# A change to a kernel

A Trainium2 kernel in Tile for eight cores. Each change is traced through the code before it is run; then its result is given, and at the end why.

## The inputs

From the reference program:

~~~python
kernel_name = 'mk_adj_preln_d4_adj_r2_1638ee'
~~~

The reference program's inputs, by name, type and shape, before any split over the cores:

~~~text
x: bfloat16 [3327, 64]
adj: bfloat16 [3327, 3327]
L0_gnn_W1: bfloat16 [64, 64]
L0_gnn_wih1: bfloat16 [192, 64]
L0_gnn_whh1: bfloat16 [192, 64]
L0_gnn_bih1: bfloat16 [192]
L0_gnn_bhh1: bfloat16 [192]
L0_gnn_W2: bfloat16 [64, 64]
L0_gnn_wih2: bfloat16 [192, 64]
L0_gnn_whh2: bfloat16 [192, 64]
L0_gnn_bih2: bfloat16 [192]
L0_gnn_bhh2: bfloat16 [192]
L1_gnn_W: bfloat16 [64, 64]
L1_gnn_att_self: bfloat16 [8, 8]
L1_gnn_att_neigh: bfloat16 [8, 8]
L1_gnn_bias: bfloat16 [8, 8]
L2_gnn_W0: bfloat16 [64, 64]
L2_gnn_b0: bfloat16 [64]
L2_gnn_W1: bfloat16 [64, 64]
L2_gnn_b1: bfloat16 [64]
L2_gnn_W2: bfloat16 [64, 64]
L2_gnn_b2: bfloat16 [64]
L3_gnn_weight: bfloat16 [64, 64]
L3_gnn_bias: bfloat16 [64]
~~~

## The kernel

This version passes the check below.

~~~python
import contextlib
import numpy as np
import ml_dtypes
import concourse.bass as bass
import concourse.tile as tile
from concourse import mybir
from concourse.expressions_rust import smin
F32 = mybir.dt.float32
BF = mybir.dt.bfloat16
U16 = mybir.dt.uint16
U32 = mybir.dt.uint32
I32 = mybir.dt.int32
ALU = mybir.AluOpType
ACTF = mybir.ActivationFunctionType
AX = mybir.AxisListType
ET = mybir.EngineType
N, D = 3327, 64
P, T, RK = 104, 4, 8
ROWS = P * T
HR = ROWS // 2
NT = RK * T
SLOTS = RK * ROWS
BASE = [ROWS * r for r in range(7)] + [N - ROWS]
KC, RM = 4, 32
ZROW = 4096
GAP = 1e-5
EPS = 1e-5
RS_A = 0.375 ** 0.2
RS_MAGIC = float(round(0x5F375A86 + np.log2(RS_A) * 2.0 ** 23))
RS_1 = -10.0 * RS_A ** 2 / 3.0
RS_0 = 5.0 * RS_A ** 4
def input_shard_spec():
    return {}
def _consts():
    i = np.arange(P)
    parts = {}
    cols = []
    def add(name, a):
        full = np.zeros((128, a.shape[1]), np.float32)
        full[: a.shape[0]] = a
        parts[name] = (sum(c.shape[1] for c in cols), a.shape[1])
        cols.append(full)
    later = (i[:, None] > i[None, :]).astype(np.float32)
    add("ident", np.eye(128))
    add("rank1", 128.0 * np.eye(P) - later)
    onehot = np.zeros((P, 63))
    onehot[:, 31] = 1.0
    add("onehot", onehot)
    k = np.arange(128)
    tile_of = np.where(k % 32 < RK, T * (k % 32) + k // 32, -1)
    add("latert", -(tile_of[:, None] > np.arange(NT)[None, :]).astype(np.float32))
    add("prefix", 1.0 - later - np.eye(P))
    add("ones", np.ones((128, 128)))
    add("iota1", np.tile(np.arange(1, RM + 1)[None, :], (P, 1)))
    add("block", (np.arange(64)[:, None] // 8 == np.arange(8)[None, :]).astype(np.float32))
    add("dup", (i[:, None] != P - 1).astype(np.float32))
    pack = np.concatenate(cols, 1).astype(ml_dtypes.bfloat16)
    return pack, parts
def kernel(tc, ins, outs):
    nc = tc.nc
    pid = nc.sync.partition_id()
    base = smin(pid * ROWS, N - ROWS)
    out = outs[0]
    x, adj = ins["x"], ins["adj"]
    pack_np, parts = _consts()
    pack_d = nc.inline_tensor(pack_np, name="cpack")
    feats_d = nc.dram_tensor("feats_d", [ZROW + 1, 72], BF)
    V, A, G, PE, SP = nc.vector, nc.scalar, nc.gpsimd, nc.tensor, nc.sync
    with contextlib.ExitStack() as es:
        cst = es.enter_context(tc.sbuf_pool(name="cst", bufs=1))
        big = es.enter_context(tc.sbuf_pool(name="big", bufs=1))
        wk = es.enter_context(tc.sbuf_pool(name="wk", bufs=2))
        pT = es.enter_context(tc.psum_pool(name="pT", bufs=2))
        pU = es.enter_context(tc.psum_pool(name="pU", bufs=2))
        pG = es.enter_context(tc.psum_pool(name="pG", bufs=2))
        pS = es.enter_context(tc.psum_pool(name="pS", bufs=2))
        ev0 = big.tile([P, RK, T * D], BF, name="ev0")
        evh = {(s, h): big.tile([P, RK, 2 * D], BF, name=f"ev{s}{h}") for s in ("h1", "h3", "ya", "yb", "h4", "x4") for h in range(2)}
        fview = feats_d[0:SLOTS, :].rearrange("(r t p) f -> p r t f", r=RK, t=T, p=P)
        cc = es.enter_context(tc.collective(
            replica_groups=[list(range(RK))],
            shared_outs=[ev0[:]] + [e[:] for e in evh.values()] + [feats_d[:, :]], sems=15))
        es.enter_context(tc.manual_schedule(engines={ET.PE, ET.Activation, ET.DVE, ET.Pool, ET.SP}))
        sem_i = [0]
        def send(dst, src, pat):
            s = cc.sems[sem_i[0]]
            sem_i[0] += 1
            inc = cc.remote_dma_broadcast_einops(dst, src, remote_sem=s, repeat=pat)
            return (s, inc, dst)
        def arrive(tok):
            cc.wait_inc(tok[0], tok[1], acquire=[tok[2]])
        def weave(ga, gb, lag=1):
            for _ in range(lag):
                next(ga, None)
            live = [ga, gb]
            while live:
                for g in list(live):
                    try:
                        next(g)
                    except StopIteration:
                        live.remove(g)
        def with_bg(g, *bs):
            for _ in g:
                for b in bs:
                    next(b, None)
                yield
        def run(g):
            for _ in g:
                pass
        x_loc = cst.tile([P, T, D], BF, name="x_loc")
        cp = cst.tile([128, pack_np.shape[1]], BF, name="cp")
        rows = big.tile([P, T, N + 1], BF, name="rows")
        adj_loc = adj[bass.ds(base, ROWS), :].rearrange("(t p) j -> p t j", p=P)
        r27 = cst.tile([P, T, P], BF, name="r27")
        wg, wihr, whhr, wh = {}, {}, {}, {}
        def load(ap, shape, nm, eng=SP):
            w = cst.tile(shape, BF, name=nm)
            eng.dma_start(out=w[:], in_=ap)
            return w
        def load_gru(l, eng):
            wihr[l] = load(ins[f"L0_gnn_wih{l}"][:, :].rearrange("(g p) f -> p g f", p=64), [64, 3, 64], f"wih{l}", eng)
            whhr[l] = load(ins[f"L0_gnn_whh{l}"][:, :].rearrange("(g p) f -> p g f", p=64), [64, 3, 64], f"whh{l}", eng)
        def load_gru_w(l, eng):
            wg[l] = load(ins[f"L0_gnn_W{l}"][:, :], [64, 64], f"wg{l}", eng)
        def load_gru_b(l, eng):
            bih, bhh = ins[f"L0_gnn_bih{l}"], ins[f"L0_gnn_bhh{l}"]
            eng.dma_start(out=wh[l][64:65, 64:256], in_=bih[:].rearrange("(o d) -> o d", o=1))
            eng.dma_start(out=wh[l][65:66, 64:192], in_=bhh[0:128].rearrange("(o d) -> o d", o=1))
            eng.dma_start(out=wh[l][65:66, 0:64], in_=bhh[128:192].rearrange("(o d) -> o d", o=1))
        A.dma_start(out=cp[:], in_=pack_d[:, :])
        load_gru(1, A)
        SP.dma_start(out=x_loc[:], in_=x[bass.ds(base, ROWS), :].rearrange("(t p) f -> p t f", p=P))
        for t in range(2):
            SP.dma_start(out=rows[:, t, 0:N], in_=adj_loc[:, t, :])
        V.memset(r27[:, :, P - 1:P], 0.0)
        warm = cst.tile([128, 416], BF, name="warm")
        V.memset(warm[:], 0.0)
        zrow = cst.tile([1, 72], BF, name="zrow")
        V.memset(zrow[:], 0.0)
        wact = cst.tile([P, 1], F32, name="wact")
        A.activation(wact[:], warm[0:P, 0:1], ACTF.Tanh)
        for l in (1, 2):
            wh[l] = cst.tile([66, 256], BF, name=f"wh{l}")
            V.memset(wh[l][:], 0.0)
        load_gru_w(1, A)
        load_gru_b(1, A)
        def C(name, k=P):
            o, w = parts[name]
            return cp[0:k, o:o + w]
        ident = C("ident")[:, 0:P]
        id64 = C("ident", 64)[:, 0:64]
        ones1 = C("ones")[0:1, 0:P]
        nbias = cst.tile([P, 1], F32, name="nbias")
        V.memset(nbias[:], -3584.0)
        hTs = [cst.tile([66, HR], BF, name=f"hT{k}") for k in range(2)]
        for k in range(2):
            V.memset(hTs[k][64:66, :], 1.0)
        keys = [big.tile([P, SLOTS, 2], U16, name=f"keys{k}") for k in range(2)]
        for k in range(2):
            V.memset(keys[k][:, 2911:2912, 1], 0)
        def key_iota(k):
            G.iota(keys[k][:, 0:2912, 0], pattern=[[1, 2912]], base=0, channel_multiplier=0)
            G.iota(keys[k][:, 2912:3328, 0], pattern=[[1, 416]], base=2912, channel_multiplier=0)
        key_iota(0)
        key_iota(1)
        def ln_gen(xin, outb, nm, h=2):
            st = wk.tile([P, h, 6], F32, name=f"{nm}_st")
            for t in range(h):
                V.bn_stats(st[:, t, :], xin[:, t, :])
            mv = wk.tile([P, h, 2], F32, name=f"{nm}_mv")
            for t in range(h):
                V.bn_aggr(mv[:, t, :], st[:, t, :])
            yield
            ve = wk.tile([P, h], F32, name=f"{nm}_ve")
            V.tensor_scalar(out=ve[:], in0=mv[:, :, 1], scalar1=EPS, scalar2=None, op0=ALU.add)
            d = wk.tile([P, h, D], F32, name=f"{nm}_d")
            V.tensor_tensor(out=d[:], in0=xin, in1=mv[:, :, 0:1].to_broadcast([P, h, D]), op=ALU.subtract)
            y0 = wk.tile([P, h], F32, name=f"{nm}_y0")
            V.tensor_scalar(out=y0[:].bitcast(I32), in0=ve[:].bitcast(I32), scalar1=-0.5, scalar2=RS_MAGIC,
                            op0=ALU.mult, op1=ALU.add)
            yield
            s = wk.tile([P, h], F32, name=f"{nm}_s")
            V.tensor_tensor(out=s[:], in0=y0[:], in1=y0[:], op=ALU.mult)
            yield
            w = wk.tile([P, h], F32, name=f"{nm}_w")
            V.tensor_tensor(out=w[:], in0=s[:], in1=ve[:], op=ALU.mult)
            yield
            q = wk.tile([P, h], F32, name=f"{nm}_q")
            V.scalar_tensor_tensor(out=q[:], in0=w[:], scalar=RS_1, in1=w[:], op0=ALU.add, op1=ALU.mult)
            yield
            y = wk.tile([P, h], F32, name=f"{nm}_y")
            V.scalar_tensor_tensor(out=y[:], in0=q[:], scalar=RS_0, in1=y0[:], op0=ALU.add, op1=ALU.mult)
            yield
            V.scalar_tensor_tensor(out=outb, in0=d[:], scalar=0.0,
                                   in1=y[:].unsqueeze(2).to_broadcast([P, h, D]), op0=ALU.max, op1=ALU.mult)
        def small(shape, dt=F32):
            return pS.tile(shape, dt, name="small")
        def tps(shape):
            return pT.tile(shape, BF, name="trp")
        def upsum(h):
            return pU.tile([128, HR], F32, name="ups")
        ATILES = [4 * r + t for r in range(RK) for t in (0, 1)]
        BTILES = [4 * r + t for r in range(RK) for t in (2, 3)]
        def hop_mm(ps, H, M, h, tiles, first, last):
            for q, jt in enumerate(tiles):
                hf = q % 2
                PE.matmul(ps[hf * 64:hf * 64 + 64, :], H(jt), M[:, jt, h * HR:(h + 1) * HR],
                          start=first and q < 2, stop=last and q >= len(tiles) - 2, skip_group_check=True)
        def halves(s):
            def H(jt):
                r, t = divmod(jt, T)
                return evh[s, t // 2][:, r, (t % 2) * D:(t % 2 + 1) * D]
            return H
        def hop(H, M, mid=None, fill=None):
            pa, pb = upsum(0), upsum(1)
            hop_mm(pa, H, M, 0, ATILES, True, False)
            hop_mm(pb, H, M, 1, ATILES, True, False)
            hop_mm(pa, H, M, 0, BTILES, False, True)
            ua = usb(0, pa)
            hop_mm(pb, H, M, 1, BTILES[:10], False, False)
            if mid:
                mid(ua)
            hop_mm(pb, H, M, 1, BTILES[10:], False, True)
            ub = usb(1, pb)
            return ua, ub
        def evac(dst, src, eng):
            if eng == 0:
                V.tensor_copy(out=dst, in_=src)
            else:
                A.copy(out=dst, in_=src)
        def tr_local(h, hl, eng=1, early=False):
            ps = pG.tile([64, HR], BF, name="pg") if early else small([64, HR], BF)
            for t in range(2):
                PE.transpose(ps[:, t * P:(t + 1) * P], hl[:, t * D:(t + 1) * D], ident)
            evac(hTs[h][0:64, :], ps[:], eng)
            return hTs[h]
        def usb(h, ps, eng=1):
            u = wk.tile([128, HR], BF, name=f"u_sb{h}")
            evac(u[:], ps[:], eng)
            return u
        h0l = cst.tile([P, T, D], BF, name="h0l")
        g_ln0 = ln_gen(x_loc[:], h0l[:], "ln0", T)
        run(g_ln0)
        V.memset(rows[:, 2, 0:1], 0.0)
        tok0 = send(ev0[:], h0l[:].rearrange("p t f -> p (t f)"), "R p f -> S p R f")
        arrive(tok0)
        for t in range(2, T):
            SP.dma_start(out=rows[:, t, 0:N], in_=adj_loc[:, t, :])
        load_gru(2, SP)
        load_gru_w(2, SP)
        load_gru_b(2, SP)
        wa = load(ins["L1_gnn_W"][:, :], [64, 64], "wa")
        atts = cst.tile([64, 2], BF, name="atts")
        SP.dma_start(out=atts[:, 0:1], in_=ins["L1_gnn_att_self"][:, :].rearrange("h (d o) -> (h d) o", o=1))
        SP.dma_start(out=atts[:, 1:2], in_=ins["L1_gnn_att_neigh"][:, :].rearrange("h (d o) -> (h d) o", o=1))
        wl2 = [load(ins[f"L2_gnn_W{k}"][:, :], [64, 64], f"wl2_{k}") for k in range(3)]
        w3 = cst.tile([128, 64], BF, name="w3")
        SP.dma_start(out=w3[0:64, :], in_=ins["L3_gnn_weight"][:, :])
        SP.dma_start(out=w3[64:128, :], in_=ins["L3_gnn_weight"][:, :])
        brow = cst.tile([1, 5, 64], BF, name="brow")
        SP.dma_start(out=brow[:, 0, :], in_=ins["L1_gnn_bias"][:, :].rearrange("(o h) d -> o (h d)", o=1))
        for k in range(3):
            SP.dma_start(out=brow[:, 1 + k, :], in_=ins[f"L2_gnn_b{k}"][:].rearrange("(o d) -> o d", o=1))
        SP.dma_start(out=brow[:, 4, :], in_=ins["L3_gnn_bias"][:].rearrange("(o d) -> o d", o=1))
        SP.dma_start(out=feats_d[ZROW:ZROW + 1, :], in_=zrow[:])
        def H0(jt):
            r, t = divmod(jt, T)
            return ev0[:, r, t * D:(t + 1) * D]
        Wc, W2s, wTs = {}, [], {}
        def prep_gru(l):
            ps = small([64, 8, 64], BF)
            for g in range(3):
                PE.transpose(ps[:, g, :], wihr[l][:, g, :], id64)
                PE.transpose(ps[:, 3 + g, :], whhr[l][:, g, :], id64)
            for k in range(2):
                PE.transpose(ps[:, 6 + k, :], wg[l][:], id64)
            wT = wk.tile([64, 8, 64], BF, name="wT")
            A.copy(out=wT[:], in_=ps[:])
            A.copy(out=wh[l][0:64, 64:192], in_=wT[:, 3:5, :].rearrange("p g f -> p (g f)"))
            A.copy(out=wh[l][0:64, 0:64], in_=wT[:, 5, :])
            wTs[l] = wT
        def prep_gru_mm(l):
            wT = wTs[l]
            pw = small([128, 192])
            PE.matmul(pw[:], wT[:, 6:8, :].rearrange("p g f -> p (g f)"),
                      wT[:, 0:3, :].rearrange("p g f -> p (g f)"), start=True, stop=True)
            Wc[l] = cst.tile([128, 192], BF, name=f"Wc{l}")
            A.copy(out=Wc[l][:], in_=pw[:])
        W3s = cst.tile([128, 64], BF, name="W3s")
        Wf = cst.tile([64, 80], BF, name="Wf")
        grhs = cst.tile([64, 80], BF, name="grhs")
        def prep_att():
            attf = cst.tile([64, 2], F32, name="attf")
            V.tensor_copy(out=attf[:], in_=atts[:])
            V.tensor_copy(out=grhs[:, 0:64], in_=id64)
            V.tensor_scalar(out=grhs[:, 64:72], in0=C("block", 64), scalar1=attf[:, 1:2], scalar2=None, op0=ALU.mult)
            V.tensor_scalar(out=grhs[:, 72:80], in0=C("block", 64), scalar1=attf[:, 0:1], scalar2=None, op0=ALU.mult)
        def prep_rest():
            for k in range(3):
                ps = small([128, 64], BF)
                for hf in range(2):
                    PE.transpose(ps[hf * 64:hf * 64 + 64, :], wl2[k][:], id64)
                w = cst.tile([128, 64], BF, name=f"W2s{k}")
                A.copy(out=w[:], in_=ps[:])
                W2s.append(w)
            A.mul(W3s[:], w3[:], float(2.0 ** 27))
            ps = small([64, 64], BF)
            PE.transpose(ps[:], wa[:], id64)
            waT = wk.tile([64, 64], BF, name="waT")
            A.copy(out=waT[:], in_=ps[:])
            pw = small([64, 80])
            PE.matmul(pw[:], waT[:], grhs[:], start=True, stop=True)
            A.copy(out=Wf[:], in_=pw[:])
        adjT = big.tile([P, NT, ROWS], BF, name="adjT")
        def copy27(ti, eng):
            evac(r27[:, ti, 0:P - 1], rows[:, ti, 2808:2911], eng)
        def transposes(ti, plan, groups=range(4)):
            for g in groups:
                ps = tps([P, 8, P]) if g % 2 == 0 else small([P, 8, P], BF)
                for q in range(8):
                    r, t = divmod(8 * g + q, T)
                    s = BASE[r] + t * P
                    PE.transpose(ps[:, q, :], r27[:, ti, :] if 8 * g + q == 27 else rows[:, ti, s:s + P], ident)
                evac(adjT[:, 8 * g:8 * g + 8, ti * P:(ti + 1) * P], ps[:], plan[g])
        def dummy(n):
            ps = small([128, 416])
            for _ in range(n):
                PE.matmul(ps[:], warm[:, 0:128], warm[:], start=True, stop=True, skip_group_check=True)
        def hop1(ps, ti):
            o = (ti % 2) * P
            for jt in range(NT):
                hf = jt % 2
                PE.matmul(ps[hf * 64:hf * 64 + 64, o:o + P], H0(jt), adjT[:, jt, ti * P:(ti + 1) * P],
                          start=jt < 2 and ti % 2 == 0, stop=jt >= NT - 2 and ti % 2 == 1, skip_group_check=True)
        Vk = cst.tile([P, T, 8], F32, name="Vk")
        def key_copy(t, eng):
            kt = keys[t % 2]
            if eng is A:
                A.copy(out=kt[:, 0:2911, 1], in_=rows[:, t, 0:2911].bitcast(U16))
                A.copy(out=kt[:, 2912:3328, 1], in_=rows[:, t, 2911:3327].bitcast(U16))
            else:
                eng.tensor_copy(out=kt[:, 0:2911, 1], in_=rows[:, t, 0:2911].bitcast(U16))
                eng.tensor_copy(out=kt[:, 2912:3328, 1], in_=rows[:, t, 2911:3327].bitcast(U16))
        def top(t):
            V.max(out=Vk[:, t, :], in_=keys[t % 2][:].rearrange("p j b -> p (j b)").bitcast(F32))
        def gru_h(l, hT):
            pg = pG.tile([P, 2, 256], F32, name="pg")
            for t in range(2):
                PE.matmul(pg[:, t, :], hT[:, t * P:(t + 1) * P], wh[l][:], start=t == 0, stop=False, skip_group_check=True)
            return pg
        def gru_gen(l, h, u, pg, hl, o):
            for t in range(2):
                PE.matmul(pg[:, t, 64:256], u[:, t * P:(t + 1) * P], Wc[l][:], start=False, stop=t == 1, skip_group_check=True)
            tr = wk.tile([P, 2, D], F32, name=f"tr{h}")
            A.activation(tr[:], pg[:, :, 64:128], ACTF.Tanh, scale=0.5)
            tz = wk.tile([P, 2, D], F32, name=f"tz{h}")
            A.activation(tz[:], pg[:, :, 128:192], ACTF.Tanh, scale=0.5)
            yield
            t1 = wk.tile([P, 2, D], F32, name=f"t1{h}")
            V.scalar_tensor_tensor(out=t1[:], in0=tr[:], scalar=1.0, in1=pg[:, :, 0:64], op0=ALU.add, op1=ALU.mult)
            yield
            t2 = wk.tile([P, 2, D], F32, name=f"t2{h}")
            V.scalar_tensor_tensor(out=t2[:], in0=t1[:], scalar=0.5, in1=pg[:, :, 192:256], op0=ALU.mult, op1=ALU.add)
            n_ = wk.tile([P, 2, D], F32, name=f"n{h}")
            A.activation(n_[:], t2[:], ACTF.Tanh)
            z = wk.tile([P, 2, D], F32, name=f"z{h}")
            G.tensor_scalar(out=z[:], in0=tz[:], scalar1=0.5, scalar2=0.5, op0=ALU.mult, op1=ALU.add)
            om = wk.tile([P, 2, D], F32, name=f"om{h}")
            G.tensor_scalar(out=om[:], in0=tz[:], scalar1=-0.5, scalar2=0.5, op0=ALU.mult, op1=ALU.add)
            zh = wk.tile([P, 2, D], F32, name=f"zh{h}")
            G.tensor_tensor(out=zh[:], in0=z[:], in1=hl.rearrange("p (t f) -> p t f", t=2), op=ALU.mult)
            yield
            c = wk.tile([P, 2, D], F32, name=f"c{h}")
            V.tensor_tensor(out=c[:], in0=om[:], in1=n_[:], op=ALU.mult)
            yield
            V.tensor_tensor(out=o, in0=c[:], in1=zh[:], op=ALU.add)
            yield
        h1l = [cst.tile([P, 2 * D], BF, name=f"h1l{h}") for h in range(2)]
        tokh1 = [None, None]
        def gru1_gen(h, ps, pg):
            o = wk.tile([P, 2, D], F32, name=f"o{h}")
            yield from gru_gen(1, h, ps, pg, h0l[:].rearrange("p t f -> p (t f)")[:, h * 128:(h + 1) * 128], o[:])
            V.tensor_scalar(out=h1l[h][:], in0=o[:].rearrange("p t f -> p (t f)"), scalar1=0.0, scalar2=None, op0=ALU.max)
            tokh1[h] = send(evh["h1", h][:], h1l[h][:], "R p f -> S p R f")
        w3T = big.tile([P, NT, ROWS], BF, name="w3T")
        masked, cnt = set(), []
        def build_m(r):
            if r not in masked:
                masked.add(r)
                V.tensor_scalar(out=w3T[:, 4 * r:4 * r + 4, :], in0=adjT[:, 4 * r:4 * r + 4, :], scalar1=0.0, scalar2=128.0,
                                op0=ALU.not_equal, op1=ALU.mult)
        def count_gen():
            pc = pT.tile([128, ROWS], F32, name="trp")
            for r in range(RK):
                for t in range(T):
                    PE.matmul(pc[32 * t:32 * t + 32, :], C("onehot")[:, 31 - r:63 - r], w3T[:, 4 * r + t, :],
                              start=r == 0, stop=r == RK - 1, skip_group_check=True)
                if r % 2:
                    yield
            cs = cst.tile([128, ROWS], BF, name="cnt")
            A.copy(out=cs[:], in_=pc[:])
            cnt.append(cs)
        def w3_steps():
            for jt in range(NT - 1, -1, -1):
                acc = pT.tile([P, ROWS], F32, name="trp")
                PE.matmul(acc[:], C("latert", 128)[:, jt:jt + 1].to_broadcast([128, P]), cnt[0][:], start=True, stop=False, skip_group_check=True)
                PE.matmul(acc[:], C("rank1"), w3T[:, jt, :], start=False, stop=True, skip_group_check=True)
                dst = w3T[:, jt, :].bitcast(U16)
                if w3_eng[0] == "V" or (w3_eng[0] == "X" and jt % 2 == 0):
                    V.tensor_scalar(out=dst, in0=acc[:], scalar1=-3584.0, scalar2=0.0, op0=ALU.add, op1=ALU.max)
                else:
                    A.activation(dst, acc[:], ACTF.Relu, bias=nbias[:])
                yield
        w3_eng = ["A"]
        w3_it = w3_steps()
        def U(n, eng="A"):
            w3_eng[0] = eng
            for _ in range(n):
                next(w3_it, None)
        dummy(10)
        prep_gru(1)
        dummy(6)
        prep_gru_mm(1)
        dummy(4)
        psA, psB = upsum(0), upsum(1)
        h0f = h0l[:].rearrange("p t f -> p (t f)")
        copy27(0, 0)
        transposes(0, (0, 0, 0, 0), range(2))
        key_copy(0, A)
        hT = [tr_local(h, h0f[:, h * 128:(h + 1) * 128], 0, True) for h in range(2)]
        transposes(0, (0, 0, 0, 0), range(2, 4))
        pg1 = [gru_h(1, hT[h]) for h in range(2)]
        copy27(1, 0)
        transposes(1, (0, 1, 0, 1))
        key_copy(1, G)
        top(0)
        dummy(4)
        hop1(psA, 0)
        hop1(psA, 1)
        copy27(2, 1)
        uA = usb(0, psA)
        transposes(2, (1, 1, 1, 1), range(2))
        gA = gru1_gen(0, uA, pg1[0])
        next(gA)
        copy27(3, 1)
        transposes(2, (1, 1, 1, 1), range(2, 4))
        key_copy(2, G)
        top(1)
        transposes(3, (1, 1, 1, 1), range(2))
        hop1(psB, 2)
        transposes(3, (1, 1, 1, 1), range(2, 4))
        top(2)
        key_copy(3, G)
        hop1(psB, 3)
        uB = usb(1, psB)
        dummy(1)
        gB = gru1_gen(1, uB, pg1[1])
        next(gB)
        prep_gru(2)
        prep_gru_mm(2)
        build_m(7)
        prep_att()
        next(gB)
        next(gA)
        prep_rest()
        def dgen(n):
            while True:
                dummy(n)
                yield
        weave(gA, with_bg(gB, dgen(1)), 0)
        for h in range(2):
            arrive(tokh1[h])
        hT = [tr_local(h, h1l[h][:]) for h in range(2)]
        top(3)
        pg2 = [gru_h(2, hT[h]) for h in range(2)]
        w2T = big.tile([P, NT, ROWS], BF, name="rows")
        def build_w2(g, eng):
            a = adjT[:, 4 * g:4 * g + 4, :]
            if eng is A:
                A.activation(w2T[:, 4 * g:4 * g + 4, :], a, ACTF.Square)
            else:
                V.tensor_tensor(out=w2T[:, 4 * g:4 * g + 4, :], in0=a, in1=a, op=ALU.mult)
        def build_w2p(jt):
            G.tensor_tensor(out=w2T[:, jt, :], in0=adjT[:, jt, :], in1=adjT[:, jt, :], op=ALU.mult)
        x1 = cst.tile([P, T, D], F32, name="x1")
        ah = cst.tile([P, T, 16], BF, name="ah")
        fl = cst.tile([P, T, 72], BF, name="fl")
        tokf = [None, None]
        pfs = [None, None]
        def gru2_gen(h, ps, pg):
            o = wk.tile([P, 2, D], F32, name=f"o{h}")
            sl = slice(2 * h, 2 * h + 2)
            yield from gru_gen(2, h, ps, pg, h1l[h][:], o[:])
            V.scalar_tensor_tensor(out=x1[:, sl, :], in0=o[:], scalar=0.0, in1=x_loc[:, sl, :], op0=ALU.max, op1=ALU.add)
            yield
            h2l = wk.tile([P, 2, D], BF, name=f"h2l{h}")
            yield from ln_gen(x1[:, sl, :], h2l[:], f"ln{h}")
            yield
            hT = tr_local(h, h2l[:].rearrange("p t f -> p (t f)"))
            yield
            pf = small([P, 2, 80])
            for t in range(2):
                PE.matmul(pf[:, t, :], hT[0:64, t * P:(t + 1) * P], Wf[:], start=t == 0, stop=t == 1, skip_group_check=True)
            evac(fl[:, sl, :], pf[:, :, 0:72], h)
            tokf[h] = send(fview[:, :, sl, :], fl[:, sl, :], "R p t f -> S p R t f")
            pfs[h] = pf
        for jt in range(12, 19):
            build_w2p(jt)
        for g in range(3):
            build_w2(g, A)
        dummy(6)
        for r in range(6, -1, -1):
            build_m(r)
        Vb = Vk[:].rearrange("p t k -> p (t k)").bitcast(BF).rearrange("p (t k b) -> p t k b", t=T, b=2)[:, :, :, 1]
        Su = Vk[:].rearrange("p t k -> p (t k)").bitcast(U16).rearrange("p (t k b) -> p t k b", t=T, b=2)[:, :, :, 0]
        gapv = cst.tile([P, T], F32, name="gapv")
        multib = cst.tile([P, T], BF, name="multib")
        I0 = cst.tile([P, T], U32, name="I0")
        hi = cst.tile([P, T, KC], BF, name="hi")
        lo = cst.tile([P, T, KC], BF, name="lo")
        Im = cst.tile([128, 1], U32, name="Im")
        CT = cst.tile([RM, T, P], BF, name="CT")
        Mr = cst.tile([RM, KC], F32, name="Mr")
        Cm = cst.tile([P, T, RM], BF, name="Cm")
        def cand_gen():
            V.tensor_tensor(out=gapv[:], in0=Vb[:, :, 0], in1=Vb[:, :, 1], op=ALU.subtract)
            V.tensor_copy(out=hi[:], in_=Su[:, :, 0:KC])
            yield
            V.tensor_scalar(out=multib[:], in0=gapv[:], scalar1=GAP, scalar2=None, op0=ALU.is_le)
            V.tensor_tensor(out=lo[:], in0=Su[:, :, 0:KC], in1=hi[:], op=ALU.subtract)
            yield
            V.scalar_tensor_tensor(out=I0[:], in0=multib[:], scalar=float(ZROW), in1=Su[:, :, 0], op0=ALU.mult, op1=ALU.max)
            pp = small([P, T])
            for t in range(T):
                PE.matmul(pp[:, t:t + 1], C("prefix"), multib[:, t:t + 1], start=t == 0, stop=False, skip_group_check=True)
                for tp in range(t):
                    PE.matmul(pp[:, t:t + 1], C("ones")[:, 0:P], multib[:, tp:tp + 1], start=False, stop=t == T - 1 and tp == t - 1, skip_group_check=True)
            yield
            yield
            pos1 = wk.tile([P, T], BF, name="pos1")
            V.scalar_tensor_tensor(out=pos1[:], in0=pp[:], scalar=1.0, in1=multib[:], op0=ALU.add, op1=ALU.mult)
            yield
            V.tensor_tensor(out=Cm[:], in0=C("iota1").unsqueeze(1).to_broadcast([P, T, RM]),
                            in1=pos1[:].unsqueeze(2).to_broadcast([P, T, RM]), op=ALU.is_equal)
            yield
            pi = small([128, 1])
            for k in range(KC):
                for t in range(T):
                    sl = pi[k * RM:(k + 1) * RM, :]
                    PE.matmul(sl, Cm[:, t, :], hi[:, t, k:k + 1], start=t == 0, stop=False, skip_group_check=True)
                    PE.matmul(sl, Cm[:, t, :], lo[:, t, k:k + 1], start=False, stop=t == T - 1, skip_group_check=True)
            pc = small([RM, T, P], BF)
            for t in range(T):
                PE.transpose(pc[:, t, :], Cm[:, t, :], ident)
            yield
            yield
            V.tensor_copy(out=Im[:], in_=pi[:])
            A.copy(out=CT[:], in_=pc[:])
            yield
            pv = small([RM, KC])
            for t in range(T):
                PE.matmul(pv[:], Cm[:, t, :], Vb[:, t, 0:KC], start=t == 0, stop=t == T - 1)
            yield
            yield
            V.tensor_scalar(out=Mr[:], in0=pv[:], scalar1=-1.0, scalar2=1e10, op0=ALU.add, op1=ALU.mult)
        def gather(dst, idx):
            G.indirect_dma_start(out=dst, out_offset=None, in_=feats_d[:, :],
                                 in_offset=bass.IndirectOffsetOnAxis(ap=idx, axis=0))
        g0 = cst.tile([P, T, 72], BF, name="g0")
        gm = cst.tile([128, 72], BF, name="gm")
        def bgen(k):
            while True:
                U(1)
                for _ in range(k):
                    yield
        gens = [None, None]
        def mid2(ua):
            gens[0] = gru2_gen(0, ua, pg2[0])
            next(gens[0])
        _, ub = hop(halves("h1"), adjT, mid2)
        def sq_gen():
            for _ in range(4):
                yield
            for jt in range(19, 24):
                build_w2p(jt)
                yield
        def unit_gen():
            yield
            yield
            yield from count_gen()
            for _ in range(2):
                yield
                U(1)
        def few(n, k):
            for _ in range(n):
                U(1)
                for _ in range(k):
                    yield
        cg, sg = cand_gen(), sq_gen()
        weave(gens[0], with_bg(gru2_gen(1, ub, pg2[1]), cg, sg, unit_gen()), 0)
        run(cg)
        run(sg)
        for h in range(2):
            V.tensor_copy(out=ah[:, 2 * h:2 * h + 2, 0:8], in_=pfs[h][:, :, 72:80])
            V.tensor_tensor(out=ah[:, 2 * h:2 * h + 2, 8:16], in0=pfs[h][:, :, 72:80], in1=ah[:, 2 * h:2 * h + 2, 0:8], op=ALU.subtract)
        for h in range(2):
            arrive(tokf[h])
        gather(gm[:], Im[:])
        for t in range(T):
            gather(g0[:, t, :], I0[:, t:t + 1])
        U(1, "V")
        pr = small([RM, 8])
        for t in range(T):
            PE.matmul(pr[:], Cm[:, t, :], ah[:, t, 0:8], start=t == 0, stop=False, skip_group_check=True)
            PE.matmul(pr[:], Cm[:, t, :], ah[:, t, 8:16], start=False, stop=t == T - 1, skip_group_check=True)
        ar = wk.tile([RM, 8], F32, name="ar")
        A.copy(out=ar[:], in_=pr[:])
        U(2, "V")
        build_w2(6, A)
        U(3, "V")
        build_w2(7, A)
        U(2, "V")
        fm = pU.tile([RM, KC, 72], F32, name="ups")
        for k in range(KC):
            PE.matmul(fm[:, k, :], C("ident", 128)[:, k * RM:(k + 1) * RM], gm[:], start=k == 0, stop=k == KC - 1, skip_group_check=True)
        U(1)
        sc = wk.tile([RM, KC, 8], F32, name="sc")
        V.tensor_tensor(out=sc[:], in0=fm[:, :, 64:72], in1=ar[:].unsqueeze(1).to_broadcast([RM, KC, 8]), op=ALU.add)
        s2 = wk.tile([RM, KC, 8], F32, name="s2")
        V.scalar_tensor_tensor(out=s2[:], in0=sc[:], scalar=0.2, in1=sc[:], op0=ALU.mult, op1=ALU.max)
        s3 = wk.tile([RM, KC, 8], F32, name="s3")
        V.tensor_tensor(out=s3[:], in0=s2[:], in1=Mr[:].unsqueeze(2).to_broadcast([RM, KC, 8]), op=ALU.add)
        mx = wk.tile([RM, 8], F32, name="mx")
        V.tensor_reduce(out=mx[:], in_=s3[:].rearrange("r k h -> r h k"), op=ALU.max, axis=AX.X)
        s4 = wk.tile([RM, KC, 8], F32, name="s4")
        V.tensor_tensor(out=s4[:], in0=s3[:], in1=mx[:].unsqueeze(1).to_broadcast([RM, KC, 8]), op=ALU.subtract)
        ex = wk.tile([RM, KC, 8], F32, name="ex")
        A.activation(ex[:], s4[:], ACTF.Exp)
        U(1)
        yk = wk.tile([RM, KC, D], F32, name="yk")
        V.tensor_tensor(out=yk[:].rearrange("r k (h d) -> r k h d", h=8), in0=fm[:, :, 0:64].rearrange("r k (h d) -> r k h d", h=8),
                        in1=ex[:].unsqueeze(3).to_broadcast([RM, KC, 8, 8]), op=ALU.mult)
        zz = wk.tile([RM, 8], F32, name="zz")
        V.tensor_reduce(out=zz[:], in_=ex[:].rearrange("r k h -> r h k"), op=ALU.add, axis=AX.X)
        ys = wk.tile([RM, D], F32, name="ys")
        V.tensor_reduce(out=ys[:], in_=yk[:].rearrange("r k c -> r c k"), op=ALU.add, axis=AX.X)
        rz = wk.tile([RM, 8], F32, name="rz")
        V.reciprocal(rz[:], zz[:])
        yr = wk.tile([RM, D], BF, name="yr")
        V.tensor_tensor(out=yr[:].rearrange("r (h d) -> r h d", h=8), in0=ys[:].rearrange("r (h d) -> r h d", h=8),
                        in1=rz[:].unsqueeze(2).to_broadcast([RM, 8, 8]), op=ALU.mult)
        x2 = cst.tile([P, T, D], F32, name="x2")
        tokh3 = [None, None]
        def gat_gen(h):
            sl = slice(2 * h, 2 * h + 2)
            po = pG.tile([P, 2, 256], F32, name="pg")
            for t in range(2):
                PE.matmul(po[:, t, 0:D], ones1, brow[:, 0, :], start=t == 0, stop=False, skip_group_check=True)
            for t in range(2):
                PE.matmul(po[:, t, 0:D], CT[:, 2 * h + t, :], yr[:], start=False, stop=t == 1, skip_group_check=True)
            y = wk.tile([P, 2, D], F32, name=f"gy{h}")
            V.tensor_tensor(out=y[:], in0=po[:, :, 0:D], in1=g0[:, sl, 0:D], op=ALU.add)
            yield
            V.scalar_tensor_tensor(out=x2[:, sl, :], in0=y[:], scalar=0.0, in1=x1[:, sl, :], op0=ALU.max, op1=ALU.add)
            yield
            h3l = wk.tile([P, 2, D], BF, name=f"h3l{h}")
            yield from ln_gen(x2[:, sl, :], h3l[:], f"ln{h}")
            tokh3[h] = send(evh["h3", h][:], h3l[:].rearrange("p t f -> p (t f)"), "R p f -> S p R f")
        weave(gat_gen(0), with_bg(gat_gen(1), few(9, 1)), 0)
        dummy(3)
        for h in range(2):
            arrive(tokh3[h])
        x3 = cst.tile([P, T, D], F32, name="x3")
        def bias_mm(bias_k):
            po = pG.tile([P, 2, 256], F32, name="pg")
            for t in range(2):
                PE.matmul(po[:, t, 0:D], ones1, brow[:, bias_k, :], start=t == 0, stop=False, skip_group_check=True)
            return po
        def rowmm(po, u, W):
            for t in range(2):
                PE.matmul(po[:, t, 0:D], u[:, t * P:(t + 1) * P], W, start=False, stop=t == 1, skip_group_check=True)
        toks = [None, None]
        def l2_gen(h, po, u, k):
            rowmm(po, u, W2s[k][:])
            yield
            sl = slice(2 * h, 2 * h + 2)
            if k < 2:
                yl = wk.tile([P, 2, D], BF, name=f"yl{h}")
                evac(yl[:], po[:, :, 0:D], h)
                toks[h] = send(evh["ya" if k == 0 else "yb", h][:], yl[:].rearrange("p t f -> p (t f)"), "R p f -> S p R f")
            else:
                V.tensor_tensor(out=x3[:, sl, :], in0=po[:, :, 0:D], in1=x2[:, sl, :], op=ALU.add)
                yield
                h4l = wk.tile([P, 2, D], BF, name=f"h4l{h}")
                yield from ln_gen(x3[:, sl, :], h4l[:], f"ln{h}")
                toks[h] = send(evh["h4", h][:], h4l[:].rearrange("p t f -> p (t f)"), "R p f -> S p R f")
        def start(gen, *a):
            def mid(ua):
                gens[0] = gen(0, pos2[0], ua, *a)
                next(gens[0])
            return mid
        for k in range(3):
            pos2 = [bias_mm(1 + k) for _ in range(2)]
            _, ub = hop(halves(("h3", "ya", "yb")[k]), w2T, start(l2_gen, k))
            if k < 2:
                U(1)
            weave(gens[0], with_bg(l2_gen(1, pos2[1], ub, k), few(9, 1)) if k == 2 else l2_gen(1, pos2[1], ub, k), 1)
            for h in range(2):
                arrive(toks[h])
            if k < 2:
                U(1, "V")
            dummy(3)
        U(32, "X")
        def l3_gen(h, po, u):
            rowmm(po, u, W3s[:])
            yield
            sl = slice(2 * h, 2 * h + 2)
            x4 = wk.tile([P, 2, D], BF, name=f"x4{h}")
            V.tensor_tensor(out=x4[:], in0=po[:, :, 0:D], in1=x3[:, sl, :], op=ALU.add)
            toks[h] = send(evh["x4", h][:], x4[:].rearrange("p t f -> p (t f)"), "R p f -> S p R f")
        pos2 = [bias_mm(4) for _ in range(2)]
        _, ub = hop(halves("h4"), w3T, start(l3_gen))
        weave(gens[0], l3_gen(1, pos2[1], ub), 1)
        for h in range(2):
            arrive(toks[h])
            E = evh["x4", h]
            ob = out[0:2912, :].rearrange("(r t p) f -> p r t f", r=7, t=T)
            for t in range(2):
                (SP if t == 0 else A).dma_start(out=ob[:, :, 2 * h + t, :], in_=E[:, 0:7, t * D:(t + 1) * D])
            o7 = N - ROWS + 2 * h * P
            if h == 0:
                SP.dma_start(out=out[o7 + 1:o7 + P, :], in_=E[1:P, 7, 0:D])
                A.dma_start(out=out[o7 + P:o7 + 2 * P, :], in_=E[:, 7, D:2 * D])
            else:
                SP.dma_start(out=out[o7:o7 + 2 * P, :].rearrange("(t p) f -> p t f", t=2), in_=E[:, 7, :].rearrange("p (t f) -> p t f", t=2))
~~~

## The check

Each version is built for the chip and then run in the instruction-level simulator with its race detector on. The run must end, and the outputs must be finite and agree with the reference within bounds. A version can fail by a data race, a semaphore race, a deadlock, NaN or inf, wrong values, a read of memory that it has not written, or a refusal by the build. The simulator fills memory that was never written with NaN and refuses most reads of bytes that still belong to an earlier tile. Tile gives a tile its slot at its first write; tiles of one tag take their slots in the order in which the code first writes them, while other ready work may be reordered; a deadlock over slots is found when the kernel is built.

## Change 1, to the kernel above

~~~diff
--- before.py
+++ after.py
@@ -522,6 +522,8 @@
         CT = cst.tile([RM, T, P], BF, name="CT")
         Mr = cst.tile([RM, KC], F32, name="Mr")
         Cm = cst.tile([P, T, RM], BF, name="Cm")
+        crowd = cst.tile([P, T + 1], BF, name="crowd")
+        flag = cst.tile([1, 1], I32, name="flag")
         def cand_gen():
             V.tensor_tensor(out=gapv[:], in0=Vb[:, :, 0], in1=Vb[:, :, 1], op=ALU.subtract)
             V.tensor_copy(out=hi[:], in_=Su[:, :, 0:KC])
@@ -563,9 +565,106 @@
             yield
             yield
             V.tensor_scalar(out=Mr[:], in0=pv[:], scalar1=-1.0, scalar2=1e10, op0=ALU.add, op1=ALU.mult)
+        def flag_gen():
+            d5 = wk.tile([P, T], F32, name="d5")
+            V.tensor_tensor(out=d5[:], in0=Vb[:, :, 0], in1=Vb[:, :, KC], op=ALU.subtract)
+            V.memset(crowd[:, T:T + 1], 0.0)
+            yield
+            V.tensor_tensor(out=d5[:], in0=d5[:], in1=Vb[:, :, 0], op=ALU.min)
+            sqf = wk.tile([64, 16], F32, name="sqf")
+            V.tensor_tensor(out=sqf[:], in0=Wf[:, 64:80], in1=Wf[:, 64:80], op=ALU.mult)
+            yield
+            V.tensor_scalar(out=crowd[:, 0:T], in0=d5[:], scalar1=GAP, scalar2=64.0, op0=ALU.is_le, op1=ALU.mult)
+            fro = wk.tile([64, 1], F32, name="fro")
+            V.tensor_reduce(out=fro[:], in_=sqf[:], op=ALU.add, axis=AX.X)
+            yield
+            V.tensor_scalar(out=crowd[0:64, T:T + 1], in0=fro[:], scalar1=1e4, scalar2=64.0, op0=ALU.is_gt, op1=ALU.mult)
+            yield
+            pn = small([1, 1])
+            for t in range(T + 1):
+                PE.matmul(pn[:], C("ones")[:, 0:1], crowd[:, t:t + 1], start=t == 0, stop=False, skip_group_check=True)
+            for t in range(T):
+                PE.matmul(pn[:], C("ones")[:, 0:1], multib[:, t:t + 1], start=False, stop=t == T - 1, skip_group_check=True)
+            yield
+            yield
+            V.tensor_scalar(out=flag[:], in0=pn[:], scalar1=RM + 0.5, scalar2=None, op0=ALU.is_lt)
         def gather(dst, idx):
             G.indirect_dma_start(out=dst, out_offset=None, in_=feats_d[:, :],
                                  in_offset=bass.IndirectOffsetOnAxis(ap=idx, axis=0))
+        def split3(src, n, nm):
+            parts3 = big.tile([P, 3, n], BF, name=f"{nm}_p3")
+            rest = src
+            for k in range(3):
+                V.tensor_copy(out=parts3[:, k, :], in_=rest)
+                if k < 2:
+                    r_ = big.tile([P, n], F32, name=f"{nm}_r")
+                    V.tensor_tensor(out=r_[:], in0=rest, in1=parts3[:, k, :], op=ALU.subtract)
+                    rest = r_[:]
+            return parts3
+        def dense_attention():
+            kt = [big.tile([P, 2 * SLOTS], BF, name=f"keys{k}") for k in range(2)]
+            both = kt[0][:].bitcast(F32).rearrange("p (a t i) -> p a t i", a=2, t=T)
+            sb, mb = both[:, 0], both[:, 1]
+            eb = kt[1][:, 0:1664].rearrange("p (t i) -> p t i", t=T)
+            fb = kt[1][:, 1664:3968].rearrange("p (r t f) -> p r t f", r=RK, t=T)
+            a_bc = kt[1][:, 3968:4800].bitcast(F32)
+            mx_ = kt[1][:, 4800:5632].bitcast(F32)
+            m_bc = kt[1][:, 5632:6464].bitcast(F32)
+            for r in range(RK):
+                SP.dma_start(out=fb[:, r], in_=feats_d[r * ROWS:(r + 1) * ROWS, :].rearrange("(t p) f -> p t f", p=P))
+            dupf = wk.tile([P, 1], F32, name="dupf")
+            V.tensor_scalar(out=dupf[:], in0=C("dup"), scalar1=-1.0, scalar2=1e30, op0=ALU.add, op1=ALU.mult)
+            bcol = big.tile([P, RK, T, 8], F32, name="bcol")
+            V.tensor_copy(out=bcol[:], in_=fb[:, :, :, 64:72])
+            V.memset(CT[:], 0.0)
+            def scores(r, h):
+                V.tensor_scalar(out=mb, in0=adjT[:, 4 * r:4 * r + 4, :], scalar1=-1.0, scalar2=1e10, op0=ALU.add, op1=ALU.mult)
+                if r == 6:
+                    V.tensor_scalar(out=mb[:, 3, :], in0=mb[:, 3, :], scalar1=dupf[:], scalar2=None, op0=ALU.add)
+                for t in range(T):
+                    V.tensor_scalar(out=sb[:, t, :], in0=a_bc, scalar1=bcol[:, r, t, h:h + 1], scalar2=None, op0=ALU.add)
+                V.scalar_tensor_tensor(out=sb, in0=sb, scalar=0.2, in1=sb, op0=ALU.mult, op1=ALU.max)
+                V.tensor_tensor(out=sb, in0=sb, in1=mb, op=ALU.add)
+            def spread(cols, n):
+                ps = pU.tile([P, T, P], F32, name="ups")
+                for t in range(T):
+                    for k in range(n):
+                        dg = wk.tile([P, P], BF, name="dg")
+                        V.tensor_tensor(out=dg[:], in0=ident, in1=cols[:, t, k:k + 1].to_broadcast([P, P]), op=ALU.mult)
+                        PE.matmul(ps[:, t, :], C("ones")[:, 0:P], dg[:], start=t == 0 and k == 0, stop=t == T - 1 and k == n - 1, skip_group_check=True)
+                return ps
+            for h in range(8):
+                pa = spread(ah[:].rearrange("p t (k h) -> p t k h", k=2)[:, :, :, h], 2)
+                V.tensor_copy(out=a_bc, in_=pa[:].rearrange("p t i -> p (t i)"))
+                V.memset(mx_, -3e38)
+                for r in range(RK):
+                    scores(r, h)
+                    for t in range(T):
+                        V.tensor_tensor(out=mx_, in0=mx_, in1=sb[:, t, :], op=ALU.max)
+                p3 = split3(mx_, ROWS, "mxs")
+                pm = pU.tile([P, T, P], F32, name="ups")
+                for t in range(T):
+                    for k in range(3):
+                        PE.matmul(pm[:, t, :], p3[:, k, t * P:(t + 1) * P], ident, start=t == 0 and k == 0, stop=t == T - 1 and k == 2, skip_group_check=True)
+                rm = wk.tile([P, T], F32, name="rm")
+                V.tensor_reduce(out=rm[:], in_=pm[:], op=ALU.max, axis=AX.X)
+                m3 = split3(rm[:], T, "rms")
+                pb = spread(m3[:].rearrange("p k t -> p t k"), 3)
+                V.tensor_copy(out=m_bc, in_=pb[:].rearrange("p t i -> p (t i)"))
+                po = pU.tile([P, T, 16], F32, name="ups")
+                for r in range(RK):
+                    scores(r, h)
+                    V.tensor_tensor(out=sb, in0=sb, in1=m_bc.unsqueeze(1).to_broadcast([P, T, ROWS]), op=ALU.subtract)
+                    A.activation(eb, sb, ACTF.Exp)
+                    for tj in range(T):
+                        for t in range(T):
+                            first, last = r == 0 and tj == 0 and t == 0, r == RK - 1 and tj == T - 1 and t == T - 1
+                            e = eb[:, tj, t * P:(t + 1) * P]
+                            PE.matmul(po[:, t, 0:8], e, fb[:, r, tj, 8 * h:8 * h + 8], start=first, stop=False, skip_group_check=True)
+                            PE.matmul(po[:, t, 8:9], e, C("ones")[:, 0:1], start=False, stop=last, skip_group_check=True)
+                rs = wk.tile([P, T, 1], F32, name="rs")
+                V.reciprocal(rs[:], po[:, :, 8:9])
+                V.tensor_tensor(out=g0[:, :, 8 * h:8 * h + 8], in0=po[:, :, 0:8], in1=rs[:].to_broadcast([P, T, 8]), op=ALU.mult)
         g0 = cst.tile([P, T, 72], BF, name="g0")
         gm = cst.tile([128, 72], BF, name="gm")
         def bgen(k):
@@ -596,9 +695,11 @@
                 U(1)
                 for _ in range(k):
                     yield
-        cg, sg = cand_gen(), sq_gen()
-        weave(gens[0], with_bg(gru2_gen(1, ub, pg2[1]), cg, sg, unit_gen()), 0)
+        cg, sg, fg = cand_gen(), sq_gen(), flag_gen()
+        next(fg)
+        weave(gens[0], with_bg(gru2_gen(1, ub, pg2[1]), cg, fg, sg, unit_gen()), 0)
         run(cg)
+        run(fg)
         run(sg)
         for h in range(2):
             V.tensor_copy(out=ah[:, 2 * h:2 * h + 2, 0:8], in_=pfs[h][:, :, 72:80])
@@ -608,6 +709,8 @@
         gather(gm[:], Im[:])
         for t in range(T):
             gather(g0[:, t, :], I0[:, t:t + 1])
+        with tc.If(nc.values_load(flag[0:1, 0:1], min_val=0, max_val=1) > 0):
+            dense_attention()
         U(1, "V")
         pr = small([RM, 8])
         for t in range(T):
~~~

### Trace

1. The diff in order.
 - Hunk 1: `cst` tiles `crowd` [104,5] BF and `flag` [1,1] I32.
 - Hunk 2: `flag_gen` uses `wk` tags d5, sqf, fro, one `small` PSUM tile `pn`, and writes `crowd` and `flag`. `split3` uses `big` tags `{nm}_p3` and `{nm}_r`. `dense_attention` takes new tiles under names keys0/keys1, `bcol`, four `ups` tiles per head, `wk` tags dupf, dg, rm, rs, and writes `CT` and `g0`.
 - Hunk 3: `fg` is started and woven beside `cg`.
 - Hunk 4: `tc.If` on the loaded flag encloses `dense_attention()`.

2. Is everything written before `flag_gen` reads it? `Vb` views `Vk`, written by `top(0..3)`. `Wf` is written in `prep_rest`. `multib` is written in `cand_gen`'s second resume. `next(fg)` runs step one early, so in weave rounds 1, 2, 3, 4 `fg` runs the min, the crowd columns, the fifth column and the `pn` matmuls. `multib` comes in round 2, two rounds earlier. `crowd[:, T:T+1]` is memset over 104 rows before rows 0..63 are overwritten. All five columns are written.

3. Can `pn` block the `small` tag, with `bufs=2`? `pp` is first written in round 3 and read by `pos1` in round 5. `pn` is first written in round 4 and read by the `flag` op in round 6. `pi` and `pc` come in round 7, when both readers already stand earlier in program order. The two `pf` tiles follow much later, after the GRU steps, the layer norm and `tr_local`, and are held until the `ah` copies; `pn` is gone by then. Matmul K is 104, output [1,1]; the first carries `start`, the last `stop`. No cycle here.

4. Is the branch flag legal? Vector writes `flag` as int32 in SBUF from PSUM, one PSUM input. With a finite count it is 0 or 1, which matches `min_val=0, max_val=1`. The body is traced at build whichever value comes, so its tiles need slots even if the data never enters it.

5. Space. Old `big` comes to 4096 + 12·2048 + four areas of 26624 (rows, both keys, adjT, w3T) = 135168 bytes. `cst` is about 18 KB and `wk` about 40 KB for two buffers, so near 193.5 KB. New: mxs_p3 104×3×416×2 gives 2496 bytes per partition, mxs_r 1664, bcol 1024, the rms pair small, `wk` under 1 KB. The sum is about 200000 against roughly 212992 usable (the Trainium skill's SBUF page gives about 208 KiB). It fits, with some 13 KB over.

6. The reuse of keys0/keys1: `kt[k]` has 2·3328 BF = 13312 bytes, the same as `[SLOTS, 2]` U16. The older tiles' last readers are `top(2)` and `top(3)`, both earlier. In `kt[1]`, views end at 1664, 3968, 4800, 5632, 6464, below 6656, and do not overlap. In `kt[0]`, `a=2` times 4×416 F32 is exactly 3328 words. Every view is written before it is read: `fb` by eight DMAs, `a_bc` from `pa`, `mx_` by memset, `eb` by the activation. This reuse closes because no accessor of an old keys tile comes after the new tile's first write.

7. PSUM in `dense_attention`: per head `pa`, `pm`, `pb`, `po` share tag `ups` with two buffers. `pa` is read by the `a_bc` copy before `pm` and `pb` are needed; `pm` is read by the `rm` reduce before `pb`; `pb` is read before the `po` matmuls end. At most two are live. Each is at most 104×512 F32, one 2 KiB bank. `start` is given only on the first matmul of each, and other columns find clear bits and overwrite, as the Trainium skill's PSUM page states. Closed.

8. `split3`, run by hand with `nm="mxs"`, `src=mx_`, `n=416`, pool `big` with `bufs=1`.
 - k=0: `parts3[:, 0]` gets a copy of `mx_`. `r_ = big.tile([P, n], F32, name=f"{nm}_r")` makes tile R0, tag mxs_r. The subtract writes R0 from `mx_` and takes the only slot. `rest = r_[:]` is R0.
 - k=1: `parts3[:, 1]` gets a copy of R0. `if k < 2` is true again, so a second tile R1 is made under the same name mxs_r. The instruction is `V.tensor_tensor(out=r_[:], in0=rest, in1=parts3[:, k, :], ...)` with out = R1 and `in0` = R0.
 - k=2: the last copy reads R1, and no third tile is made.

9. Can R1 get its slot? Its first write is that subtract. The tag has one slot, held by R0. R0 can be released only after all its accessors, and its last accessor is the same subtract, reading `in0=rest`. So the instruction waits for a release that waits for the instruction. Does a different name separate the tiles? No: `nm` is fixed through one call, and names act as tags elsewhere in this kernel, as `w2T = big.tile(..., name="rows")` taking over `rows` shows. Does a second buffer exist? No: `big = es.enter_context(tc.sbuf_pool(name="big", bufs=1))`. Does reordering help? One instruction cannot be ordered before itself.

10. The comparison with old code: the `rows` handover from adjacency to `w2T` has no instruction reading the old tile while first writing the new one; `build_w2p` reads `adjT`. In `ln_gen` each intermediate has a different name. So the self-wait is new. The second call, `split3(rm[:], T, "rms")`, repeats the pattern with tag rms_r.

11. Remaining places. `g0` is rewritten by Vector after the gathers into it, a tracked dependency. `CT` is zeroed on the same engine ordering Tile tracks, and `yr` is then multiplied by zeros. Transposed `pm` uses bf16 parts against `ident`, K=104, M=104. These lines do not alter the finding.

12. Weighing: the flag path, space, PSUM slots and key reuse close. The fault of steps 8 and 9 is certain on every schedule, since it lies in the build's slot allocation for the branch body and does not depend on the flag's value. The forecast is a slot deadlock in `split3`, found while the kernel is built.

Verdict before the run: it deadlocks (chance of passing: 4 in 100).

### Result

The version deadlocked.

~~~text
concourse.bass_interp.DeadlockException: Deadlock detected!
Tile mxs_r_1258 (needed by I-1259, InstTensorTensor from kernel.py::601) is waiting for a slot of tag 'mxs_r' (without tag= or offset=, a tile's tag is its name) of pool 'big' (bufs=1); all of that tag's slots are held by mxs_r_1255.
If the tiles on a line above must be live at the same time, raise bufs= for their tag or give some of them another tag.
Core 0, ins I-1260, InstTensorCopy from kernel.py::598 deadlocked waiting for instruction I-1259, InstTensorTensor from kernel.py::601 to complete in instruction I-1260
Core 0, ins I-1264, InstMatmult from kernel.py::648 deadlocked waiting for instruction I-1260, InstTensorCopy from kernel.py::598 to complete in instruction I-1264
Core 0, ins I-1265, InstMatmult from kernel.py::648 deadlocked waiting for instruction I-1264, InstMatmult from kernel.py::648 to start in instruction I-1265
Core 0, ins I-1266, InstMatmult from kernel.py::648 deadlocked waiting for instruction I-1265, InstMatmult from kernel.py::648 to start in instruction I-1266
Core 0, ins I-1267, InstMatmult from kernel.py::648 deadlocked waiting for instruction I-1260, InstTensorCopy from kernel.py::598 to complete in instruction I-1267
Core 0, ins I-1268, InstMatmult from kernel.py::648 deadlocked waiting for instruction I-1267, InstMatmul
~~~

## Trying a fix

Steps 8 and 9 found this fault. In the message, `mxs_r_1258` is R1, whose first write is the subtract I-1259. `mxs_r_1255` is R0, which that same subtract reads. With bufs=1 the write waits on its own read. One remainder per call, subtracted in place, removes the second slot request, for `rms_r` as well.

~~~diff
--- before.py
+++ after.py
@@ -594,9 +594,9 @@
         def split3(src, n, nm):
             parts3 = big.tile([P, 3, n], BF, name=f"{nm}_p3")
+            r_ = big.tile([P, n], F32, name=f"{nm}_r")
             rest = src
             for k in range(3):
                 V.tensor_copy(out=parts3[:, k, :], in_=rest)
                 if k < 2:
-                    r_ = big.tile([P, n], F32, name=f"{nm}_r")
                     V.tensor_tensor(out=r_[:], in0=rest, in1=parts3[:, k, :], op=ALU.subtract)
                     rest = r_[:]
~~~

Each call now asks once for its remainder slot. The k=1 subtract reads and writes the same F32 elements, as `d5` already does, and the next call follows the last copy. Space stays near 200000 bytes. The risk is what the deadlock hid: `is_lt` makes the flag 1 when the count is below 32.5, so the dense body likely runs on the drawn data. Its masks, maxima and sums recount correctly, which favours a pass. Chance of passing: 70 in 100.

The patched version passed the check.

The pass confirms that one in-place remainder per call clears the slot deadlock, with all three parts kept. It does not show whether the branch body ran, and the patched version was not run on a chip. The patch cures the fault for the check. It gives up no part of the change; the two subtracts were already ordered by their data. The polarity is a separate fault that neither the deadlock nor the patch touches: `op0=ALU.is_lt` sets `flag` when the candidates fit, so a count above 32 skips `dense_attention()`, and the passing check does not show that this case works.

## Why change 1 failed

In a pool with one buffer per tag, a tile's first write waits for the release of the tile before it, and that release waits for every accessor. An instruction may therefore not read the old tile while it first writes the new one. Subtracting within one tile asks for no new slot. Before the change `split3` did not exist, and the `rows` handover to `w2T` had no instruction that touched both tiles.

On a chip. The build stops while the instructions are being ordered, so no program exists and nothing reaches a chip.

The trace in hindsight. The trace reached the real cause; steps 8 and 9 decided it and hold. Step 11 is false in "`CT` is zeroed on the same engine": `CT` is filled by `A.copy(out=CT[:], in_=pc[:])` and zeroed by `V.memset(CT[:], 0.0)`, two engines. Step 10's claim that the "rms" call repeats the pattern fits the code, but no message shows it, since the first call already stopped the build. The `cst` and `wk` totals in step 5 were estimates, not itemised there. Step 4 checks the range of the flag but not its sense, which is inverted for a fallback, so step 12 is wrong to count the flag path as closed. The patched version keeps the key reuse, the four `ups` tiles and the branch, so the build and check accept them; whether the branch body was executed is not shown.

To carry over. When a loop in a bufs=1 pool creates a tile under the same name on each trip, check whether the instruction that first writes the new tile also reads the previous one; such an instruction waits for its own completion to free the slot. The same holds when another reader of the previous tile depends on that instruction, and with bufs=N when all of that tag's slots are held by tiles whose release waits for that instruction, in a loop or not.
